# A change to a kernel

A Trainium2 kernel in raw Bass. Each change is traced through the code before it is run; then its result is given, and at the end why.

## The inputs

The reference program's inputs, by name, type and shape:

~~~text
L0_attn_X: float32 [2, 1024, 128]
L0_attn_Wq: float32 [16, 128, 128]
L0_attn_bq: float32 [16, 128]
L0_attn_Wk: float32 [16, 128, 128]
L0_attn_bk: float32 [16, 128]
L0_attn_Wv: float32 [16, 128, 64]
L0_attn_bv: float32 [16, 64]
L0_attn_Wo: float32 [1024, 128]
L0_attn_bo: float32 [128]
L0_attn_gamma: float32 [128]
L0_attn_beta: float32 [128]
L0_attn_lam: float32 []
L0_ffn_index_b: int32 [256]
L0_ffn_index_t: int32 [256]
L0_ffn_sw1: float32 [64, 128]
L0_ffn_sb1: float32 [64]
L0_ffn_sw2: float32 [64, 128]
L0_ffn_sb2: float32 [64]
L0_ffn_sw3: float32 [128, 64]
L0_ffn_sb3: float32 [128]
L0_ffn_s_ln_g: float32 [64]
L0_ffn_s_ln_b: float32 [64]
L0_ffn_sg_w: float32 [1, 128]
L0_ffn_sg_b: float32 [1]
L0_ffn_eg_w: float32 [8, 128]
L0_ffn_eg_b: float32 [8]
L0_ffn_exp_bias: float32 [8]
L0_ffn_ew1: float32 [8, 64, 128]
L0_ffn_eb1: float32 [8, 64]
L0_ffn_ew2: float32 [8, 64, 128]
L0_ffn_eb2: float32 [8, 64]
L0_ffn_ew3: float32 [8, 128, 64]
L0_ffn_eb3: float32 [8, 128]
L0_ffn_sel_ln_g: float32 [64]
L0_ffn_sel_ln_b: float32 [64]
L1_attn_wq_w: float32 [128, 128]
L1_attn_wq_b: float32 [128]
L1_attn_wk_w: float32 [128, 128]
L1_attn_wk_b: float32 [128]
L1_attn_wv_w: float32 [128, 128]
L1_attn_wv_b: float32 [128]
L1_attn_wo_w: float32 [128, 128]
L1_attn_wo_b: float32 [128]
L1_ffn_W_r: float32 [128, 128]
L1_ffn_W_k: float32 [128, 128]
L1_ffn_W_v: float32 [128, 128]
L1_ffn_mu_r: float32 [128]
L1_ffn_mu_k: float32 [128]
~~~

## The kernel

This version passes the check below. Parts that the changes do not touch are left out, as marked.

~~~python
import concourse.bass as bass
from concourse import mybir
from contextlib import ExitStack
F32 = mybir.dt.float32
F16 = mybir.dt.float16
I32 = mybir.dt.int32
ALU = mybir.AluOpType
ACT = mybir.ActivationFunctionType
AX = mybir.AxisListType
B, T, E = 2, 1024, 128
NT = T // 128
TT = B * NT
N = B * T
# ... lines 14 to 17 left out
NX, HE = 8, 64
M = 256
# ... lines 20 to 24 left out
def two_layers(nc, a, out):
    ctx = ExitStack()
    with ctx:
        def sb(name, shape, dt=F32):
            return ctx.enter_context(nc.sbuf_tensor(name, shape, dt))
        def sem(name):
            return ctx.enter_context(nc.semaphore(name))
        PS = ctx.enter_context(nc.psum_tensor("PS", [128, 8, 512], F32))
        OT, MISC = PS[:, 6, :], PS[:, 7, :]
        TRB = PS[:, 6, :]
        x = sb("x", [128, TT, E])
        xT = sb("xT", [128, N])
        t1 = sb("t1", [128, TT, E])
        t2 = sb("t2", [128, TT, E])
        t3 = sb("t3", [128, TT, E])
        yT = sb("yT", [128, N])
        ering = sb("ering", [128, 8, 2, HF])
        eflat = ering[:, :, :, :].rearrange("p a b c -> p (a b c)")
# ... lines 43 to 53 left out
        ident = sb("ident", [128, 128])
        ident16 = sb("ident16", [128, 128], F16)
        ones = sb("ones", [128, 64])
# ... lines 57 to 59 left out
        ew1T = sb("ew1T", [128, NX * HE])
        ew2T = sb("ew2T", [128, NX * HE])
        ew3P = sb("ew3P", [128, NX // 2, E])
        small = sb("small", [128, 320])
        sw3T, gwT = small[0:HE, 0:128], small[:, 128:137]
        sw3B = small[0:HE + 1, 0:128]
# ... lines 66 to 69 left out
        sb12_b = sb("sb12_b", [128, 2 * HE])
        eb1_b = sb("eb1_b", [128, NX * HE])
        eb2_b = sb("eb2_b", [128, NX * HE])
        xb_b = sb("xb_b", [128, NX])
        gb_b = sb("gb_b", [128, 1 + NX])
        wvb_b = sb("wvb_b", [128, E])
        eb9 = sb("eb9", [NX + 1, E])
        cols = sb("cols", [128, 16])
        BO, WOB, MUR, MUK, SLG, SLB, LAM, ZERO, PIDX, OMR, OMK, SEG, SEB = range(13)
        ib_b = sb("ib_b", [128, 2, M], I32)
        icol = sb("icol", [128, 2, 2], I32)
        fb = sb("fb", [128, M])
        fcol = sb("fcol", [128, 2])
# ... lines 83 to 86 left out
        st6 = sb("st6", [128, TT + 2, 6])
        mv = sb("mv", [128, TT + 2, 2])
# ... lines 89 to 92 left out
        rstd = sb("rstd", [128, TT + 2])
        nb = sb("nb", [128, TT])
        wm = sb("wm", [128, 2])
        kw = sb("kw", [128, NX])
        var = sb("var", [128, 2, TT + 2])
# ... lines 98 to 104 left out
        mrow = sb("mrow", [1, N], F16)
        kmask = sb("kmask", [128, TT])
        va = sb("va", [128, TT, E])
        gt = sb("gt", [128, 2, 48])
# ... lines 109 to 115 left out
        E1 = [eflat[:, i * T:i * T + T] for i in range(4)]
        E2 = [eflat[:, (4 + i) * T:(4 + i) * T + T] for i in range(4)]
        PT = [[v.rearrange("p (k q) -> p k q", k=4) for v in pair] for pair in (
            (flat(t2), flat(t3)), (flat(va), acc[:, :, :, :].rearrange("p b s t -> p (b s t)")),
            (r16(16384, 4096).bitcast(F32), r16(20480, 4096).bitcast(F32)))]
        VS = [v.rearrange("p (k c) -> p k c", k=4) for v in (
# ... lines 122 to 132 stand in the diff
        SH, SHh = [upper[:, 1280 + 1024 * i:2304 + 1024 * i].rearrange("p (i h) -> p i h", h=HE) for i in range(2)]
        SE = flat(t3)[:, 0:1024].rearrange("p (i h) -> p i h", h=HE)
        xm = yc[:, 0:M]
        ohT = on[0:NX + 1, 0:M]
        F = osb[:, 0:M].rearrange("p (k c) -> p k c", k=2)
        RB = (osb, rcp)
# ... lines 139 to 142 left out
        QZ = [[t[:, :].bitcast(F16).rearrange("p (g t) -> p g t", g=2) for t in (flat(t1), flat(t2))],
              [r16(16384 + i * 4096, 4096).rearrange("p (g t) -> p g t", g=2) for i in range(2)]]
        hs1 = eflat[:, 2 * HF:3 * HF].bitcast(F16).rearrange("p (i c) -> p i c", i=2)
# ... lines 146 to 174 left out
        s_sub_ok = sem("s_sub_ok")
        s_tr_mm = sem("s_tr_mm")
# ... lines 177 to 192 left out
        s_yt_mm = sem("s_yt_mm")
# ... lines 194 to 199 left out
        s_zt_mm = sem("s_zt_mm")
        s_zt_ev = sem("s_zt_ev")
# ... lines 202 to 206 left out
        s_sel_mm = sem("s_sel_mm")
        s_wm_ok = sem("s_wm_ok")
        s_ln_ok = sem("s_ln_ok")
        s_yn_act = sem("s_yn_act")
        s_x2_act = sem("s_x2_act")
        s_x3_act = sem("s_x3_act")
# ... lines 213 to 218 stand in the diff
        s_gat_mm = sem("s_gat_mm")
        s_gat_ev = sem("s_gat_ev")
        s_m_mm = sem("s_m_mm")
        s_act_a = sem("s_act_a")
        s_act_b = sem("s_act_b")
        s_zs_ok = sem("s_zs_ok")
        s_zst_mm = sem("s_zst_mm")
        s_zst_ev = sem("s_zst_ev")
# ... lines 227 to 288 left out
        def chained(eng, done):
            count = [0]
            def link(ins):
                count[0] += 1
                ins.then_inc(done, 1)
                eng.wait_ge(done, count[0])
            return link
        block = ctx.enter_context(nc.Block())
        last0 = 2 * H0
# ... lines 298 to 312 left out
        def bc(name, n):
            return a[name].rearrange("(o n) -> o n", o=1).to_broadcast([128, n])
# ... lines 315 to 317 left out
        def _(sp):
# ... lines 319 to 321 left out
            def col(i, nme, done, n=128, lo=0):
                sp.dma_start(cols[lo:lo + n, i:i + 1], a[nme].rearrange("(p o) -> p o", o=1)).then_inc(done, 16)
# ... lines 324 to 329 left out
            for k in range(2):
                sp.dma_start(rawf[0:16, 3028 + 128 * k:3156 + 128 * k].rearrange("h (c d) -> h c d", c=2),
                             a["L0_attn_bk"][:, 64 * k:64 * k + 64].unsqueeze(1).to_broadcast([16, 2, 64])).then_inc(s_ld_b, 16)
# ... lines 333 to 335 left out
            sp.dma_start(cols[:, LAM:LAM + 1], a["L0_attn_lam"].rearrange("(o n) -> o n", o=1).to_broadcast([128, 1])).then_inc(s_ld_l0, 16)
            sp.dma_start(wv_s[:, :, :], a["L0_attn_Wv"][0:2].rearrange("h e d -> e h d")).then_inc(s_ld_wv, 16)
            def load_weights():
# ... lines 339 to 347 left out
                sp.dma_start(rawf[:, 2304:2816].rearrange("p (e h) -> p e h", e=NX), a["L0_ffn_ew3"].rearrange("e d h -> d e h")).then_inc(s_ld_w, 16)
                sp.dma_start(rawf[:, 2816:2880], a["L0_ffn_sw3"]).then_inc(s_ld_w, 16)
            def load_rest():
# ... lines 351 to 356 left out
                col(SLG, "L0_ffn_s_ln_g", s_ld_c, HE)
                col(SLB, "L0_ffn_s_ln_b", s_ld_c, HE)
                sp.dma_start(gam_b[:, :], bc("L0_attn_gamma", E)).then_inc(s_ld_c, 16)
                sp.dma_start(bet_b[:, :], bc("L0_attn_beta", E)).then_inc(s_ld_c, 16)
                sp.dma_start(sb12_b[:, 0:HE], bc("L0_ffn_sb1", HE)).then_inc(s_ld_c, 16)
                sp.dma_start(sb12_b[:, HE:2 * HE], bc("L0_ffn_sb2", HE)).then_inc(s_ld_c, 16)
                for row9 in (eb9[8:9, :], small[HE:HE + 1, 0:128]):
                    sp.dma_start(row9, a["L0_ffn_sb3"].rearrange("(o n) -> o n", o=1)).then_inc(s_ld_c, 16)
                for k in range(2):
                    col(SEG, "L0_ffn_sel_ln_g", s_ld_c, HE, HE * k)
                    col(SEB, "L0_ffn_sel_ln_b", s_ld_c, HE, HE * k)
                sp.dma_start(eb1_b[:, :], a["L0_ffn_eb1"].rearrange("e (o h) -> o (e h)", o=1).to_broadcast([128, NX * HE])).then_inc(s_ld_c, 16)
                sp.dma_start(eb2_b[:, :], a["L0_ffn_eb2"].rearrange("e (o h) -> o (e h)", o=1).to_broadcast([128, NX * HE])).then_inc(s_ld_c, 16)
                sp.dma_start(xb_b[:, :], bc("L0_ffn_exp_bias", NX)).then_inc(s_ld_c, 16)
                sp.dma_start(gb_b[:, 0:1], bc("L0_ffn_sg_b", 1)).then_inc(s_ld_c, 16)
                sp.dma_start(gb_b[:, 1:9], bc("L0_ffn_eg_b", NX)).then_inc(s_ld_c, 16)
                sp.dma_start(wvb_b[:, :], bc("L1_attn_wv_b", E)).then_inc(s_ld_c, 16)
                sp.dma_start(eb9[0:NX, :], a["L0_ffn_eb3"]).then_inc(s_ld_c, 16)
                sp.dma_start(ib_b[:, 0, :], bc("L0_ffn_index_b", M)).then_inc(s_ld_c, 16)
                sp.dma_start(ib_b[:, 1, :], bc("L0_ffn_index_t", M)).then_inc(s_ld_c, 16)
# ... lines 377 to 381 left out
            def spread_r(n, half):
# ... lines 383 to 389 left out
                sp.dma_start(RB[n % 2][64 * half:64 * half + 64, :],
                             scr[half:half + 1, :].to_broadcast([64, HF])).then_inc(s_rb_dma[n % 2][half], 16)
# ... lines 392 to 396 left out
            for n in range(-1, last0 + 1):
                h, b = divmod(n, 2)
                own = 0 <= n < last0
# ... lines 400 to 411 left out
                if own and n % 4 == 2 and n + 2 < last0:
# ... lines 413 to 417 left out
                if n + 1 < last0:
                    swap_q(n + 1)
                if n == -1:
                    sp.dma_start(bv_b[:, :], a["L0_attn_bv"].rearrange("h (o d) -> o (h d)", o=1).to_broadcast([128, H0 * D0])).then_inc(s_ld_l0, 16)
# ... lines 422 to 450 left out
            def sums_back1(hf):
# ... lines 452 to 456 left out
                for j in range(4):
                    sp.dma_start(rcp[32 * j:32 * j + 32, :], scr1[j * HF:j * HF + HF].rearrange(
                        "(o q) -> o q", o=1).to_broadcast([32, HF])).then_inc(s_rcp_dma1, 16)
# ... lines 460 to 481 left out
        def _(pool):
            P = nc.gpsimd
            link = chained(pool, s_pool_chain)
            for idt in (ident, ident16):
                link(P.memset(idt[:, :], 0.0))
                P.affine_select(out=idt[:, :], in_=idt[:, :], compare_op=ALU.not_equal, fill=1.0, base=0,
                                pattern=[[-1, 128]], channel_multiplier=1).then_inc(s_ident_ok, 1)
            P.memset(ones[:, :], 1.0).then_inc(s_ones_ok, 1)
            def scale_q(h):
# ... lines 491 to 493 left out
                P.tensor_scalar(wq_s[:, :], wq_raw[:, :], SCALE0, 1.0, ALU.mult, ALU.mult).then_inc(s_wqs_ok, 1)
            def subtract(n, s):
# ... lines 496 to 498 left out
                P.tensor_scalar(e2, e2, rho[:, s:s + 1], 1.0, ALU.mult, ALU.mult).then_inc(s_scl_ok, 1)
                pool.wait_ge(s_scl_ok, q + 1)
                P.tensor_tensor(e1, e1, e2, ALU.subtract).then_inc(s_sub_ok, 1)
# ... lines 502 to 505 left out
            def prepare(n, s):
                if (n, s) == (1, 0):
                    pool.wait_ge(s_ld_c, 16 * N_CONST)
                    link(P.tensor_copy(fi, ib_b[:, :, :]))
                    link(P.tensor_copy(fc, icol[:, :, :]))
                if (n, s) == (1, 1):
                    link(P.tensor_scalar(fb[:, :], fi[:, 0, :], float(T), 1.0, ALU.mult, ALU.mult))
                    link(P.tensor_tensor(fb[:, :], fb[:, :], fi[:, 1, :], ALU.add))
                if (n, s) == (1, 2):
                    link(P.tensor_scalar(fcol[:, :], fc[:, 0, :], float(T), 1.0, ALU.mult, ALU.mult))
                    P.tensor_tensor(fcol[:, :], fcol[:, :], fc[:, 1, :], ALU.add).then_inc(s_idx_ok, 1)
                    pool.wait_ge(s_idx_ok, 1)
                if (n, s) == (1, 3):
                    P.memset(cols[:, ZERO:ZERO + 1], 0.0)
                    link(P.iota(cols[:, PIDX:PIDX + 1], [[0, 1]], base=0, channel_multiplier=1,
                                allow_small_or_imprecise_dtypes=True))
                    pool.wait_ge(s_xt_mm, 4)
                    P.iota(t1[:, :, :].rearrange("p a b -> p (a b)"), [[1, N]], base=0, channel_multiplier=0,
                           allow_small_or_imprecise_dtypes=True).then_inc(s_iota_ok, 1)
                if (n, s) == (1, 5):
                    link(P.memset(row[0:1, :, :], 0.0))
                    for qk in range(2):
                        link(P.tensor_copy(r4(4 * qk)[:, :, :, 0:8],
                                           bias1[0:1, qk, :].rearrange("o (g j d) -> o g j d", g=4, j=4)))
                if (n, s) in ((1, 6), (1, 7)):
                    for qk in range(2):
                        r = s - 5
                        link(P.tensor_copy(r4(4 * qk)[:, :, :, 8 * r:8 * r + 8],
                                           bias1[0:1, qk, :].rearrange("o (g j d) -> o g j d", g=4, j=4)))
                if (n, s) == (2, 0):
                    link(P.memset(r4(0)[:, :, :, 24:25], 1.0))
                    link(P.memset(r4(4)[:, :, :, 25:27], -1.0))
                    signs = row[0:1, 8:10, :].rearrange("o g (j c) -> o g j c", j=4)
                    link(P.memset(signs[:, 0, :, 16:24], -1.0))
                    P.memset(signs[:, 1, :, 8:16], -1.0).then_inc(s_b1_ok, 1)
                if (n, s) == (2, 1):
                    for e in range(NX):
                        P.memset(kw[:, e:e + 1], float(NX - e))
                    link(P.memset(sel[:, :, :], 0.0))
                    for e in range(2):
                        r = slice(HE * e, HE * e + HE)
                        for i in range(4):
                            link(P.tensor_copy(sel[r, i, 2 * i + e:2 * i + e + 1], cols[r, SEB:SEB + 1]))
                    P.tensor_copy(sel[0:HE, 4, 8:9], cols[0:HE, SLB:SLB + 1]).then_inc(s_sel_ok, 1)
                if (n, s) == (2, 3):
                    pool.wait_ge(s_wm_ok, 1)
                    link(P.memset(wqa[:, :, :, :], 0.0))
                if (n, s) in ((2, 4), (2, 5), (2, 6)):
                    for qk in range(2):
                        r = s - 4
                        link(P.tensor_copy(
                            wqa[:, qk, :, :].rearrange("p g (j c) -> p (g j) c", j=4)[:, :, 8 * r:8 * r + 8],
                            wt[:, WQT + qk, :].rearrange("p (h d) -> p h d", d=8)))
                if (n, s) == (2, 7):
                    P.memset(wo1[:, :, :], 0.0).then_inc(s_wqa_ok, 1)
                if (n, s) == (3, 0):
                    link(P.tensor_scalar(gam_b[:, :], gam_b[:, :], OUT_SCALE, 1.0, ALU.mult, ALU.mult))
                    link(P.tensor_scalar(bet_b[:, :], bet_b[:, :], OUT_SCALE, 1.0, ALU.mult, ALU.mult))
                if n == 3 and 1 <= s < 5:
                    pool.wait_ge(s_xn_ok, TT)
                    at = slice(4 * s - 4, 4 * s)
                    P.tensor_tensor(x[:, at, :], x[:, at, :], bet_b[:, :].unsqueeze(1).to_broadcast([128, 4, E]),
                                    ALU.add).then_inc(s_xb_ok, 1)
            scale_q(0)
            for n in range(last0):
                h, b = divmod(n, 2)
                for s in range(8):
                    subtract(n, s)
# ... lines 574 to 581 stand in the diff
                    pool.wait_ge(s_pv1, 30 * (n - 1))
                pool.wait_ge(s_v1_ev, 1)
                P.tensor_copy(vst[:, b, :, :, 0:8], va[:, b * NT:b * NT + NT, 32 * g:32 * g + 32].rearrange(
                    "p k (j d) -> p k j d", j=4)).then_inc(s_stv_ok, 1)
            def weigh1(hf):
                pool.wait_ge(s_rcp_dma1, 64 * (hf + 1))
                if hf > 0:
                    pool.wait_ge(s_y1_mm, hf)
                P.tensor_tensor(on[:, :], osb[:, :], rcp[:, :], ALU.mult).then_inc(s_on1_ok, 1)
            def parts1(hf):
# ... lines 592 to 596 left out
                P.tensor_copy(c4[:, :, 0, :], cmv).then_inc(s_chi1, 1)
                pool.wait_ge(s_chi1, hf + 1)
                P.tensor_tensor(c4[:, :, 1, :], cmv, c4[:, :, 0, :], ALU.subtract).then_inc(s_c_ok1, 1)
            def add_out1(hf):
# ... lines 601 to 605 left out
                P.tensor_tensor(yT[:, at], yT[:, at], yc[:, :], ALU.add).then_inc(s_y1_ok, 1)
# ... lines 607 to 621 left out
            for j in range(3):
                pool.wait_ge(s_om_ok, j + 1)
                at = slice(4 * j, 4 * j + 4)
                P.tensor_tensor(t3[:, at, :], t3[:, at, :], x[:, at, :], ALU.add).then_inc(s_o_ok, 1)
        @block.scalar
        def _(act):
            A = nc.scalar
            roots = [0]
            def root(lo=0, hi=TT):
                roots[0] += 1
                act.wait_ge(s_var_ok, roots[0])
                A.activation(var[:, 1, lo:hi], var[:, 0, lo:hi], ACT.Sqrt).then_inc(s_root_ok, 1)
            def keep_x(i, bank):
                act.wait_ge(s_xt_mm, i + 1)
                A.activation(xT[:, 512 * i:512 * i + 512], PS[:, bank, :], ACT.Copy).then_inc(s_xt_ev, 1)
            def keep_w(i):
                act.wait_ge(s_wprep_mm, i + 1)
                if i == 0:
                    A.activation(sw3T, MISC[0:64, 0:128], ACT.Copy)
                    A.activation(gwT, MISC[:, 128:137], ACT.Copy).then_inc(s_wprep_ev, 1)
# ... lines 642 to 644 left out
                A.activation(dst, MISC, ACT.Copy).then_inc(s_wprep_ev, 1)
            act.wait_ge(s_bias_mm, 1)
            A.activation(bqk[:, :, 0], PS[:, 4, 256:272], ACT.Copy, scale=SCALE0)
            A.activation(bqk[:, :, 1], PS[:, 4, 288:304], ACT.Copy)
            A.activation(bqk[:, :, 2], PS[:, 4, 320:336], ACT.Copy).then_inc(s_bias_ev, 1)
# ... lines 650 to 652 left out
            root(NT, TT)
            def exponent(n, s, p):
# ... lines 655 to 657 left out
                if p == 0:
                    at_least(act, s_tr_mm, 2 * (8 * n + s) - 6)
                A.activation((E1, E2)[p][s % 4], PS[:, bank:bank + 2, :].rearrange("p a b -> p (a b)"), ACT.Exp,
                             bias=nmx[:, 2 * s + p:2 * s + p + 1], scale=1.0,
                             accum_out=sums[:, s, p:p + 1]).then_inc(s_exp, 1)
            def keep_t(n, s, i):
                half = s // 4
                v = 2 * (8 * n + s) + i
                act.wait_ge(s_tr_mm, v + 1)
                if s % 4 == 0 and i == 0:
                    at_least(act, s_pv_mm, n - 1 + half)
                A.activation(PT[(2 * n + half) % 3][i][:, :, (s % 4) * 128:(s % 4) * 128 + 128],
                             TRB.rearrange("p (k q) -> p k q", k=4), ACT.Copy).then_inc(s_tr_ev, 1)
            def high_k(m, part):
# ... lines 672 to 674 left out
                A.activation(KT[m % 2][:, part, 0, :], PS[:, 2, :] if (m, part) == (0, 1) else MISC, ACT.Identity,
                             bias=bqk[:, m // 2, 1 + part:2 + part]).then_inc(s_khi_ok, 1)
            def high_q(m):
                act.wait_ge(s_q_mm, m + 1)
                at_least(act, s_fill, 16 * (m - 1))
                A.activation(QT[m % 2][:, 0, :], PS[:, Q_PAIR:Q_PAIR + 2, :].rearrange("p a b -> p (a b)"),
                             ACT.Identity, bias=bqk[:, m // 2, 0:1]).then_inc(s_qhi_ok, 1)
            for n in range(-1, last0 + 1):
                prv, own, nxt = n >= 1, 0 <= n < last0, n + 1 < last0
                for s in range(8):
# ... lines 685 to 688 left out
                    if s == 2 and n == -1:
# ... lines 690 to 693 left out
                        A.activation(gt[:, 0, 0:1], bqk[:, 0, 0:1], ACT.Exp)
# ... lines 695 to 714 left out
            def shifted(dst, src, lo, done):
                for i in range(lo, lo + NT // 2):
                    ins = A.activation(dst[:, i, :], src(i), ACT.Identity, scale=rstd[:, i:i + 1], bias=nb[:, i:i + 1])
                ins.then_inc(done, 1)
            def zeros(dst):
                act.wait_ge(s_iota_ok, 1)
                return A.activation(dst, cols[:, ZERO:ZERO + 1].to_broadcast([128, 2048]), ACT.Copy)
            def keep_x2(i):
                act.wait_ge(s_x2t_mm, i + 1)
                A.activation(xT[:, 512 * i:512 * i + 512], PS[:, i % 2, :], ACT.Copy).then_inc(s_x2t_ev, 1)
            def keep_z(i):
                act.wait_ge(s_zt_mm, i + 1)
                A.activation(yT[0:64, 512 * i:512 * i + 512], PS[0:64, 2 + i % 2, :], ACT.Identity,
                             scale=cols[0:64, SLG:SLG + 1], bias=cols[0:64, SLB:SLB + 1]).then_inc(s_zt_ev, 1)
            def gate(k):
                act.wait_ge(s_act_a, k)
            for b in range(2):
                lo = NT * b
                root(lo, lo + NT)
# ... lines 734 to 739 stand in the diff
                act.wait_ge(s_ln_ok, 2 * b + 2)
                shifted(va, lambda i: x[:, i, :], lo, s_x2_act)
                if b == 0:
                    keep_x2(0)
                    keep_x2(1)
                    zeros(flat(t2))
            act.wait_ge(s_act_a, 1)
            A.activation(SE[:, 0:NT, :], SH[:, 0:NT, :], ACT.Sigmoid).then_inc(s_act_b, 1)
            act.wait_ge(s_gat_mm, 1)
            A.activation(xm, PS[:, 6, 0:M], ACT.Copy).then_inc(s_gat_ev, 1)
# ... lines 750 to 752 left out
            A.activation(gt[:, :, 0:9], gt[:, :, 0:9], ACT.Sigmoid).then_inc(s_gate_b, 1)
            act.wait_ge(s_gate_a, 2)
            A.activation(gt[:, :, 36:37], gt[:, :, 35:36], ACT.Sigmoid).then_inc(s_gate_b, 1)
            act.wait_ge(s_act_a, 2)
            A.activation(ME[:, :, :, :].rearrange("p k e h -> p (k e h)"), MH[:, :, :, :].rearrange(
                "p k e h -> p (k e h)"), ACT.Sigmoid).then_inc(s_act_b, 1)
            act.wait_ge(s_act_a, 3)
            A.activation(SE[:, NT:TT, :], SH[:, NT:TT, :], ACT.Sigmoid).then_inc(s_act_b, 1)
            keep_z(0)
            keep_z(1)
# ... lines 763 to 775 stand in the diff
            keep_z(3)
            for b in range(2):
                act.wait_ge(s_ln_ok, 5 + b)
                shifted(t3, lambda i: x[:, i, :], NT * b, s_x3_act)
                for i in (2 * b, 2 * b + 1):
                    act.wait_ge(s_x3t_mm, i + 1)
                    A.activation(xT[:, 512 * i:512 * i + 512], PS[:, 4 + i, :], ACT.Copy).then_inc(s_x3t_ev, 1)
            A.activation(gt[:, 0, 0:1], cols[:, ZERO:ZERO + 1], ACT.Exp)
            for i in range(32):
# ... lines 785 to 790 left out
                A.activation(hs1[:, i % 2, :], PS[:, 4 + i % 4, :], ACT.Identity, scale=pcol[:, 8 + qk:9 + qk],
                             bias=pcol[:, 10 + 4 * qk + g:11 + 4 * qk + g]).then_inc(s_p1_x, 1)
            def copy_out1(hf):
# ... lines 794 to 796 left out
                A.activation(osb[:, :], OT, ACT.Copy).then_inc(s_os1_ok, 1)
            def ct_copy1(i):
# ... lines 799 to 801 left out
                A.activation(cts[:, :], CT16[0:8, :], ACT.Copy).then_inc(s_ct_ev1, 1)
            def copy_y1(hf):
                act.wait_ge(s_y1_mm, hf + 1)
                if hf < 4:
                    A.activation(yT[:, hf * HF:hf * HF + HF], MISC, ACT.Identity,
                                 bias=cols[:, WOB:WOB + 1]).then_inc(s_yc1_ok, 1)
# ... lines 808 to 810 left out
                A.activation(yc[:, :], MISC, ACT.Copy).then_inc(s_yc1_ok, 1)
            def open_r(j):
                act.wait_ge(s_r_mm, j + 1)
                A.activation(t1[:, 4 * j:4 * j + 4, :].rearrange("p a b -> p (a b)"), PS[:, BR[j], :],
                             ACT.Sigmoid).then_inc(s_r_ev, 1)
            for n in range(-1, last1 + 1):
                for t in range(32):
# ... lines 818 to 821 left out
                    if 0 <= n < last1:
# ... lines 823 to 827 left out
                        A.activation(ering[:, c % 8, :, :], PS[:, at:at + 2, :], ACT.Exp,
                                     scale=SCALE1).then_inc(s_exps1, 1)
# ... lines 830 to 843 left out
        def _(dve):
            V = nc.vector
            link = chained(dve, s_dve_chain)
            A3 = lambda ap, n: ap.unsqueeze(1).to_broadcast([128, n, ap.shape[1]])
            B3 = lambda ap, w: ap.unsqueeze(2).to_broadcast([128, ap.shape[1], w])
            def stats(tile, lo=0, hi=TT):
                for i in range(lo, hi):
                    ins = V.bn_stats(st6[:, i, :], tile(i))
                link(ins)
                for i in range(lo, hi):
                    ins = V.bn_aggr(mv[:, i, :], st6[:, i, :])
                link(ins)
# ... lines 856 to 864 left out
            def norm_x(lo):
                for i in range(lo, lo + NT):
                    V.tensor_scalar(t1[:, i, :], x[:, i, :], mv[:, i, 0:1], rstd[:, i:i + 1], ALU.subtract,
# ... lines 868 to 873 left out
            stats(lambda i: x[:, i, :], NT, TT)
# ... lines 875 to 877 left out
            def last_tiles(dst, src, lo):
                for i in range(lo + NT // 2, lo + NT):
                    ins = V.tensor_scalar(dst[:, i, :], src(i), mv[:, i, 0:1], rstd[:, i:i + 1], ALU.subtract, ALU.mult)
                return ins
            def weights_of_rows():
                dve.wait_ge(s_idx_ok, 1)
                for k in range(2):
                    ins = V.tensor_scalar(yc[:, k * M:k * M + M], fb[:, :], fcol[:, k:k + 1], None, ALU.is_equal)
                link(ins)
                link(V.reduce_sum(wm[:, :], yc[:, :].rearrange("p (k m) -> p k m", k=2), AX.X))
                V.reciprocal(wm[:, :], wm[:, :]).then_inc(s_wm_ok, 1)
            def constants():
# ... lines 890 to 893 left out
                V.tensor_tensor(eb9[:, :], eb9[:, :], MISC[0:NX + 1, 128:256], ALU.add).then_inc(s_b1_ev, 1)
                for qk in range(2):
                    ins = V.tensor_scalar(pcol[:, 10 + 4 * qk:14 + 4 * qk], pcol[:, 4 * qk:4 * qk + 4],
                                          pcol[:, 8 + qk:9 + qk], None, ALU.mult)
                ins.then_inc(s_pcol_ok, 1)
                V.tensor_scalar(cols[:, OMR:OMR + 1], cols[:, MUR:MUR + 1], -1.0, 1.0, ALU.mult, ALU.add)
                link(V.tensor_scalar(cols[:, OMK:OMK + 1], cols[:, MUK:MUK + 1], -1.0, 1.0, ALU.mult, ALU.add))
# ... lines 901 to 906 left out
            def weigh(n, b, s):
# ... lines 908 to 911 left out
                V.tensor_scalar(rho[:, s:s + 1], sums[:, s, 0:1], rr[:, b, 1, s:s + 1], cols[:, LAM:LAM + 1], ALU.mult,
# ... lines 913 to 930 left out
            def add_out(n):
                at = slice(n % 2 * T, n % 2 * T + T)
                dve.wait_ge(s_y_mm, n + 1)
                if n < 2:
                    dve.wait_ge(s_ld_l0, 48)
                    V.tensor_scalar(yT[:, at], PS[:, Y_PAIR:Y_PAIR + 2, :].rearrange("p a b -> p (a b)"),
                                    cols[:, BO:BO + 1], None, ALU.add).then_inc(s_y_ok, 1)
                    return
                dve.wait_ge(s_y_ok, n - 1)
                V.tensor_tensor(yT[:, at], yT[:, at], PS[:, Y_PAIR:Y_PAIR + 2, :].rearrange("p a b -> p (a b)"),
                                ALU.add).then_inc(s_y_ok, 1)
            def keep_v(v):
# ... lines 943 to 948 left out
                V.tensor_tensor(v_slot(p, b, i), MISC.rearrange("p (k d) -> p k d", k=4),
                                bv_b[:, 128 * p:128 * p + 128].unsqueeze(1).to_broadcast([128, 4, 128]),
                                ALU.add).then_inc(s_v_ev, 1)
            for n in range(-1, last0):
                prv, own, nxt = n >= 1, 0 <= n < last0, n + 1 < last0
                for s in range(8):
# ... lines 955 to 958 left out
                    if s == 0 and 1 <= n <= last0 - 2:
# ... lines 960 to 978 left out
                    if s == 0 and n >= 2:
                        add_out(n - 2)
                    if s == 2 and nxt and own:
                        low_q(n + 1)
                    if (n, s) == (1, 5):
                        weights_of_rows()
                    if (n, s) == (3, 2):
# ... lines 986 to 992 stand in the diff
                shift(lo, hi)
                link(last_tiles(yn, src, lo))
# ... lines 995 to 1001 stand in the diff
                for i in range(lo, hi):
                    ins = V.tensor_scalar(Gm[:, i, :], fb[:, :], float(128 * i), cols[:, PIDX:PIDX + 1], ALU.subtract,
                                          ALU.is_equal)
# ... lines 1005 to 1017 stand in the diff
                link(V.tensor_scalar(r.bitcast(I32), v.bitcast(I32), -0.5, 1597463007.0, ALU.mult, ALU.add))
                for _ in range(3):
                    link(V.tensor_tensor(q, r, r, ALU.mult))
                    link(V.scalar_tensor_tensor(out=q, in0=q, scalar=-0.5, in1=v, op0=ALU.mult, op1=ALU.mult))
                    link(V.scalar_tensor_tensor(out=r, in0=q, scalar=1.5, in1=r, op0=ALU.add, op1=ALU.mult))
            def moments(tile, lo, hi):
                for i in range(lo, hi):
                    ins = V.bn_stats(st6[:, i, :], tile(i))
                link(ins)
                for i in range(lo, hi):
                    ins = V.bn_aggr(mv[:, i, :], st6[:, i, :])
                link(ins)
# ... lines 1030 to 1037 left out
                link(V.tensor_tensor(SHh[:, lo:hi, :], SHh[:, lo:hi, :], SH[:, lo:hi, :], ALU.mult))
            def shared_out(b):
                lo, hi = NT * b, NT * b + NT
                e = SE[:, lo:hi, :]
                dve.wait_ge(s_act_b, (1, 3)[b])
                link(V.tensor_tensor(e, e, SHh[:, lo:hi, :], ALU.mult))
                moments(lambda i: SE[:, i, :], lo, hi)
# ... lines 1045 to 1054 stand in the diff
                            A3(gb_b[:, :], 2), ALU.add).then_inc(s_gate_a, 1)
            dve.wait_ge(s_gate_b, 1)
            link(V.tensor_tensor(gt[:, :, 9:17], gt[:, :, 1:9], A3(xb_b[:, :], 2), ALU.add))
            link(V.reduce_max(gt[:, :, 17:18], gt[:, :, 9:17], AX.X))
            link(V.tensor_tensor(gt[:, :, 18:26], gt[:, :, 9:17], gt[:, :, 17:18].to_broadcast([128, 2, 8]),
                                 ALU.is_equal))
            link(V.tensor_tensor(gt[:, :, 18:26], gt[:, :, 18:26], A3(kw[:, :], 2), ALU.mult))
            link(V.reduce_max(gt[:, :, 17:18], gt[:, :, 18:26], AX.X))
            link(V.tensor_tensor(gt[:, :, 26:34], gt[:, :, 18:26], gt[:, :, 17:18].to_broadcast([128, 2, 8]),
                                 ALU.is_equal))
            link(V.tensor_tensor(gt[:, :, 18:26], gt[:, :, 26:34], gt[:, :, 1:9], ALU.mult))
            link(V.reduce_sum(gt[:, :, 34:35], gt[:, :, 18:26], AX.X))
            V.tensor_tensor(gt[:, :, 35:36], gt[:, :, 34:35], gt[:, :, 0:1], ALU.subtract).then_inc(s_gate_a, 1)
            def e8(v):
                return v.rearrange("p (e c) -> p e c", c=HE)
            sm = PS[:, 2, 0:256].rearrange("p (k c) -> p k c", k=2)
            for k in range(2):
                dve.wait_ge(s_m_mm, 2 + k)
                V.tensor_tensor(MH[:, k, 0:NX, :], e8(PS[:, 4 + k, :]), e8(eb1_b[:, :]), ALU.add)
            dve.wait_ge(s_m_mm, 4)
            V.tensor_tensor(MH[:, :, NX, :], sm[:, :, 0:64], A3(sb12_b[:, 0:64], 2), ALU.add).then_inc(s_act_a, 1)
            for k in range(2):
                dve.wait_ge(s_m_mm, 5 + k)
                V.tensor_tensor(MHh[:, k, 0:NX, :], e8(PS[:, (7, 3)[k], :]), e8(eb2_b[:, :]), ALU.add)
            V.tensor_tensor(MHh[:, :, NX, :], sm[:, :, 64:128], A3(sb12_b[:, 64:128], 2), ALU.add).then_inc(s_m_ev, 1)
            shared_in(1)
            dve.wait_ge(s_m_ev, 1)
            mh, mhh, me = [v.rearrange("p k e h -> p (k e) h") for v in (MH, MHh, ME)]
            link(V.tensor_tensor(mhh, mhh, mh, ALU.mult))
# ... lines 1084 to 1090 stand in the diff
            r9 = rstd[:, :].rearrange("p (k e) -> p k e", k=2)
            link(V.tensor_tensor(r9, r9, gt[:, :, 38:47], ALU.mult))
            link(V.tensor_tensor(me, me, B3(mv[:, :, 0], HE), ALU.subtract))
            V.tensor_tensor(me, me, B3(rstd[:, :], HE), ALU.mult).then_inc(s_zs_ok, 1)
            shared_out(1)
            def add_sum(b, count):
                lo, hi = NT * b, NT * b + NT
                return V.tensor_tensor(x[:, lo:hi, :], x[:, lo:hi, :], PS[:, 2 * b:2 * b + 2, :].rearrange(
                    "p a (i c) -> p (a i) c", c=128), ALU.add)
            dve.wait_ge(s_sh_mm, 1)
            add_sum(0, 1).then_inc(s_t2_ok, 1)
            dve.wait_ge(s_t2_ok, 1)
            for b in range(2):
                dve.wait_ge(s_sc_mm, b + 1)
# ... lines 1105 to 1110 stand in the diff
            link(V.tensor_scalar(kmask[:, :], t3[:, :, 0], 0.0, None, ALU.not_equal))
            dve.wait_ge(s_x3t_ev, 4)
            V.tensor_scalar(mrow[0:1, :], xT[0:1, :], 0.0, MASKED, ALU.is_equal, ALU.mult).then_inc(s_mr_ok, 1)
            for b in range(2):
                V.tensor_copy(vst[:, b, :, :, 8:32],
                              kmask[:, b * NT:b * NT + NT].unsqueeze(2).unsqueeze(3).to_broadcast([128, NT, 4, 24])
                              ).then_inc(s_msk_ok, 1)
            dve.wait_ge(s_v1_mm, 4)
            link(V.tensor_tensor(va[:, :, :], PS[:, 0:4, :].rearrange("p a (i c) -> p (a i) c", c=128),
                                 A3(wvb_b[:, :], TT), ALU.add))
# ... lines 1121 to 1138 left out
            def norm4(j):
# ... lines 1140 to 1144 left out
                for i in range(4 * j, 4 * j + 4):
                    ins = V.tensor_scalar(t1[:, i, :], x[:, i, :], mv[:, i, 0:1], rstd[:, i:i + 1], ALU.subtract,
                                          ALU.mult)
                ins.then_inc(s_x4_ok, 1)
            def mix(j):
# ... lines 1150 to 1155 left out
                for mu, om, dst, done in ((MUK, OMK, flat(t3), s_xk_ok), (MUR, OMR, flat(va), s_xr_ok)):
                    link(V.tensor_scalar(dst[:, lo:hi], xT[:, lo:hi], cols[:, mu:mu + 1], None, ALU.mult))
                    V.scalar_tensor_tensor(out=dst[:, first:hi], in0=xT[:, first - 1:hi - 1], scalar=cols[:, om:om + 1],
                                           in1=dst[:, first:hi], op0=ALU.mult, op1=ALU.add).then_inc(done, 1)
            def square(j):
                at = slice(HF * j, HF * j + HF)
                dve.wait_ge(s_k_mm, j + 1)
                link(V.tensor_scalar(yT[:, at], PS[:, BK[j], :], 0.0, None, ALU.max))
                V.tensor_tensor(yT[:, at], yT[:, at], yT[:, at], ALU.mult).then_inc(s_k2_ok, 1)
            def open_o(j):
# ... lines 1166 to 1168 left out
                ins = V.tensor_tensor(t3[:, at, :], t1[:, at, :], PS[:, BO4[j], :].rearrange("p (i c) -> p i c", c=128),
                                      ALU.mult)
                if j < 3:
                    ins.then_inc(s_om_ok, 1)
                    return
                link(ins)
# ... lines 1175 to 1213 left out
        def _(pe):
            MM = nc.tensor.matmul
            TR = nc.tensor.transpose
            pe.wait_ge(s_ident_ok, 2)
            pe.wait_ge(s_ld_b, 48)
            TR(PS[:, 4, 256:272], rawf[0:16, 2900:3028], ident[0:16, 0:16])
            TR(PS[:, 4, 288:304], rawf[0:16, 3028:3156], ident[0:16, 0:16])
            TR(PS[:, 4, 320:336], rawf[0:16, 3156:3284], ident[0:16, 0:16]).then_inc(s_bias_mm, 1)
            def turn_x(i, bank):
                for k in range(4):
                    pe.wait_ge(s_xn_ok, 4 * i + k + 1)
                    mm = TR(PS[:, bank, k * 128:k * 128 + 128], t1[:, 4 * i + k, :], ident[:, :])
                mm.then_inc(s_xt_mm, 1)
            def turn_w(i):
                if i == 0:
                    pe.wait_ge(s_ld_w, 16 * N_W)
                    pe.wait_ge(s_klo_ok, 4)
                    TR(MISC[0:64, 0:128], rawf[:, 2816:2880], ident[:, :])
                    TR(MISC[:, 128:137], rawf[0:9, 1024:1152], ident[0:9, 0:9]).then_inc(s_wprep_mm, 1)
                    return
                pe.wait_ge(s_wprep_ev, i)
                for j in range(4):
                    at = 128 * ([0, 1, 2, 3], [4, 5, 6, 7], [9, 10, 11, 12], [13, 14, 15, 16], [18, 19, 20, 21])[i - 1][j]
                    mm = TR(MISC[:, 128 * j:128 * j + 128], rawf[:, at:at + 128], ident[:, :])
# ... lines 1238 to 1241 left out
            def scores(n, s, p):
# ... lines 1243 to 1256 left out
                elif v == 7 and n + 1 < last0:
# ... lines 1258 to 1269 left out
            def turn(n, s, i):
                if i == 0:
                    pe.wait_ge(s_sub_ok, 8 * n + s + 1)
                at_least(pe, s_tr_ev, 2 * (8 * n + s) + i)
                for j in range(4):
                    k = 4 * i + j
                    mm = TR(TRB[:, j * 128:j * 128 + 128], E1[s % 4][:, k * 128:k * 128 + 128], ident[:, :])
                mm.then_inc(s_tr_mm, 1)
# ... lines 1278 to 1289 left out
            def to_out(n):
                pe.wait_ge(s_on_ok, n + 1)
                pe.wait_ge(s_ld_wo, 32 * (n // 2 + 1))
                pe.wait_ge(s_exp, min(16 * (n + 2) - 1, 16 * last0))
                if n == last0 - 1:
# ... lines 1295 to 1340 left out
            def turn_y(b):
                pe.wait_ge(s_y_ok, last0 - 1 + b)
                pe.wait_ge(s_exp, 16 * last0)
                for i in range(NT * b, NT * b + NT):
                    mm = TR(tile_of(4 * b)(i), tok(yT, i), ident[:, :])
                    if i % 4 == 3:
                        mm.then_inc(s_yt_mm, 1)
# ... lines 1348 to 1350 left out
            for n in range(-1, last0 + 1):
                prv, own, nxt = n >= 1, 0 <= n < last0, n + 1 < last0
                for s in range(8):
# ... lines 1354 to 1385 left out
                    if s == 7 and 0 <= n <= last0 - 3:
# ... lines 1387 to 1399 left out
                    if (n, s) == (3, 2):
                        pe.wait_ge(s_klo_ok, 2 * (n + 2))
                        pe.wait_ge(s_b1_ok, 1)
                        for i in range(10):
                            mm = MM(MISC[:, i:i + 1], row[0:1, i, :], ones[0:1, 0:1], start=True, stop=True)
                        mm.then_inc(s_b1_mm, 1)
                        pe.wait_ge(s_sel_ok, 1)
                        for i in range(4):
                            MM(MISC[0:NX + 1, 128:256], sel[:, i, :], ew3P[:, i, :], start=(i == 0), stop=False)
                        MM(MISC[0:NX + 1, 128:256], sel[0:HE, 4, :], sw3T, start=False, stop=True).then_inc(s_sel_mm, 1)
                    if n == last0 and s == 2:
                        turn_y(0)
            to_out(last0 - 1)
            def turn_x2(b):
# ... lines 1414 to 1416 left out
                for i in range(NT * b, NT * b + NT):
                    mm = TR(tile_of(0)(i), va[:, i, :], ident[:, :])
                    if i % 4 == 3:
                        mm.then_inc(s_x2t_mm, 1)
            def gather(b):
                pe.wait_ge(s_gm_ok, b + 1)
                pe.wait_ge(s_tr_ev, 16 * last0)
                pe.wait_ge(s_x2_ok, b + 1)
                pe.wait_ge(s_x2_act, b + 1)
                for i in range(NT * b, NT * b + NT):
                    mm = MM(PS[:, 6, 0:M], va[:, i, :], Gm[:, i, :], start=(i == 0), stop=(i == TT - 1))
                if b == 1:
                    mm.then_inc(s_gat_mm, 1)
            def shared_h(b):
                pe.wait_ge(s_x2t_ev, 2 * b + 2)
                pe.wait_ge(s_y_ok, last0)
                for i in range(NT * b, NT * b + NT):
                    mm = MM(tile_of((2, 0)[b])(i), tok(xT, i), wt[:, SW12T, :], start=True, stop=True)
                mm.then_inc(s_h_mm, 1)
            def turn_z(b):
                pe.wait_ge(s_z_ok, b + 1)
                pe.wait_ge(s_m_ev, 1)
                at_least(pe, s_zt_ev, 2 * b)
                for i in range(NT * b, NT * b + NT):
# ... lines 1441 to 1448 stand in the diff
            turn_x2(1)
            pe.wait_ge(s_gat_ev, 1)
            for k in range(2):
                mm = MM(PS[:, 6, M + 9 * k:M + 9 * k + 9], tok(xm, k), gwT, start=True, stop=True)
            mm.then_inc(s_m_mm, 1)
            for k in range(2):
# ... lines 1455 to 1460 left out
                MM(PS[:, (7, 3)[k], :], tok(xm, k), ew2T[:, :], start=True, stop=True).then_inc(s_m_mm, 1)
            shared_h(1)
            turn_z(0)
            pe.wait_ge(s_zt_ev, 2)
            pe.wait_ge(s_h_ev, 2)
            pe.wait_ge(s_one_ok, 1)
# ... lines 1467 to 1472 stand in the diff
                    at = i % 2 * 256 + k * 128
                    mm = TR(PS[:, 4 + i // 2, at:at + 128], ME[:, k, 2 * i:2 * i + 2, :].rearrange("p e h -> p (e h)"),
                            ident[:, :])
# ... lines 1476 to 1483 stand in the diff
            for k in range(2):
                dst = PS[:, 6, k * 128:k * 128 + 128]
                at = slice(k * 128, k * 128 + 128)
                for i in range(4):
                    MM(dst, zsT[:, i, at], ew3P[:, i, :], start=(i == 0), stop=False)
# ... lines 1489 to 1495 stand in the diff
            for i in range(NT):
# ... lines 1497 to 1502 stand in the diff
                for k in range(2):
                    mm = MM(tile_of(2)(i), tok(G2[:, k, :], i), F[:, k, :], start=False, stop=(k == 1))
            mm.then_inc(s_sc_mm, 1)
            for b in range(2):
                pe.wait_ge(s_x3_ok, b + 1)
                pe.wait_ge(s_x3_act, b + 1)
                for i in range(NT * b, NT * b + NT):
                    mm = TR(tile_of(4 + 2 * b)(i), t3[:, i, :], ident[:, :])
# ... lines 1511 to 1515 left out
            def tiles(done, op):
                for i in range(TT):
# ... lines 1518 to 1581 left out
            def spread1(hf):
                pe.wait_ge(s_c_ok1, hf + 1)
                for q in range(4):
                    mm = TR(MISC.bitcast(F16)[0:8, q * 128:q * 128 + 128], c16[:, 8 * q:8 * q + 8], ident16[:, :])
# ... lines 1586 to 1596 left out
            def turn_z1(j):
# ... lines 1598 to 1604 left out
                four(BZ[j], s_z1t_mm, lambda to, i: TR(to, tok(yT, 4 * j + i), ident[:, :]))
            def turn_x4(j):
# ... lines 1607 to 1609 left out
                four(BX[j], s_x4t_mm, lambda to, i: TR(to, t1[:, 4 * j + i, :], ident[:, :]))
# ... lines 1611 to 1617 left out
            def mul_o(j):
# ... lines 1619 to 1621 left out
                four(BO4[j], s_o_mm, lambda to, i: MM(to, tok(yT, 4 * j + i), wt[:, WVV, :], start=True, stop=True))
# ... lines 1623 to 1696 left out
~~~

## The check

Each version is built for the chip and then run in the instruction-level simulator with its race detector on. The run must end, and the outputs must be finite and agree with the reference within bounds. A version can fail by a data race, a semaphore race, a deadlock, NaN or inf, wrong values, a read of memory that it has not written, or a refusal by the build. The simulator fills memory that was never written with NaN and refuses most reads of bytes that still belong to an earlier tile.

## Change 1, to the kernel above

~~~diff
--- before.py
+++ after.py
@@ -122,11 +122,11 @@
             vslot[:, 0:4, :].rearrange("p k c -> p (k c)"), vslot[:, 4:8, :].rearrange("p k c -> p (k c)"),
             r16(12288, 1024).bitcast(F32), r16(13312, 1024).bitcast(F32), r16(14336, 1024).bitcast(F32))]
         rawf = r16(16384, 8192).bitcast(F32)
-        Gm = eflat[:, 0:4096].rearrange("p (i m) -> p i m", m=M)
         G2 = eflat[:, 4096:8192].rearrange("p (k n) -> p k n", n=N)
         yn = acc[:, :, :, :].rearrange("p b s (k c) -> p (b s k) c", c=E)
         lower, upper = r16(0, 8192).bitcast(F32), r16(8192, 8192).bitcast(F32)
-        MH, MHh, ME = [lower[:, 1152 * i:1152 * i + 1152].rearrange("p (k e h) -> p k e h", k=2, e=NX + 1)
+        Gm = lower.rearrange("p (i m) -> p i m", m=M)
+        MH, MHh, ME = [eflat[:, 1152 * i:1152 * i + 1152].rearrange("p (k e h) -> p k e h", k=2, e=NX + 1)
                        for i in range(3)]
         zsT = upper[:, 0:1024].rearrange("p (i m) -> p i m", m=M)
         zmT = upper[0:HE, 1024:1280]
@@ -213,6 +213,8 @@
         s_gm_ok = sem("s_gm_ok")
         s_g2_ok = sem("s_g2_ok")
         s_one_ok = sem("s_one_ok")
+        s_oh_ok = sem("s_oh_ok")
+        s_oh_mm = sem("s_oh_mm")
         s_m_ev = sem("s_m_ev")
         s_t2_ok = sem("s_t2_ok")
         s_f_ok = sem("s_f_ok")
@@ -574,8 +576,6 @@
                     prepare(n, s)
                     if s == 6 and b == 0 and h + 1 < H0:
                         scale_q(h + 1)
-            pool.wait_ge(s_yt_mm, 4)
-            P.memset(yT[HE:HE + 1, :], 1.0).then_inc(s_one_ok, 1)
             def keep_v1(n):
                 g, b = divmod(n, 2)
                 if n >= 2:
@@ -734,6 +734,9 @@
                 act.wait_ge(s_ln_ok, 2 * b + 1)
                 shifted(yn, tile_of(4 * b), lo, s_yn_act)
                 if b == 1:
+                    act.wait_ge(s_yt_mm, 4)
+                    A.activation(yT[HE:HE + 1, :], cols[HE:HE + 1, ZERO:ZERO + 1].to_broadcast([1, N]), ACT.Identity,
+                                 scale=1.0, bias=ones[HE:HE + 1, 0:1]).then_inc(s_one_ok, 1)
                     act.wait_ge(s_pv_mm, last0)
                     zeros(rawf[:, 0:2048])
                 root(lo, lo + NT)
@@ -763,13 +766,15 @@
             act.wait_ge(s_g2_ok, 1)
             zeros(flat(t1))
             zeros(rawf[:, 2048:4096]).then_inc(s_zero_ok, 1)
+            act.wait_ge(s_oh_mm, 1)
+            A.activation(ohT, PS[0:NX + 1, 7, M:2 * M], ACT.Copy)
             for i in range(2):
                 act.wait_ge(s_zst_mm, i + 1)
                 A.activation(zsT[:, 2 * i:2 * i + 2, :].rearrange("p i m -> p (i m)"), PS[:, 4 + i, :], ACT.Identity,
                              scale=cols[:, SEG:SEG + 1], bias=0.0).then_inc(s_zst_ev, 1)
             act.wait_ge(s_zst_mm, 3)
-            A.activation(zmT, PS[0:HE, 7, 0:M], ACT.Identity, scale=cols[0:HE, SLG:SLG + 1], bias=0.0)
-            A.activation(ohT, PS[0:NX + 1, 7, M:2 * M], ACT.Copy).then_inc(s_zst_ev, 1)
+            A.activation(zmT, PS[0:HE, 2, 0:M], ACT.Identity, scale=cols[0:HE, SLG:SLG + 1],
+                         bias=0.0).then_inc(s_zst_ev, 1)
             act.wait_ge(s_eo_mm, 1)
             A.activation(F.rearrange("p k c -> p (k c)"), PS[:, 6, 0:M], ACT.Copy).then_inc(s_f_ok, 1)
             keep_z(2)
@@ -986,7 +991,7 @@
                         constants()
             weigh(last0 - 1, 1, 7)
             add_out(last0 - 2)
-            def add_y(b):
+            def sum_y(b):
                 lo, hi, src = NT * b, NT * b + NT, tile_of(4 * b)
                 dve.wait_ge(s_yt_mm, 2 * b + 2)
                 stats(src, lo, hi)
@@ -995,7 +1000,11 @@
                 dve.wait_ge(s_yn_act, b + 1)
                 link(V.tensor_tensor(yn[:, lo:hi, :], yn[:, lo:hi, :], A3(gam_b[:, :], NT), ALU.mult))
                 link(V.tensor_tensor(x[:, lo:hi, :], x[:, lo:hi, :], yn[:, lo:hi, :], ALU.add))
+            def norm_sum(b):
+                lo, hi = NT * b, NT * b + NT
                 stats(lambda i: x[:, i, :], lo, hi)
+                if b == 0:
+                    add_out(last0 - 1)
                 shift(lo, hi)
                 last_tiles(va, lambda i: x[:, i, :], lo).then_inc(s_x2_ok, 1)
             def one_hot(lo, hi):
@@ -1005,13 +1014,18 @@
                 ins.then_inc(s_gm_ok, 1)
             dve.wait_ge(s_xb_ok, 4)
             dve.wait_ge(s_iota_ok, 1)
-            add_y(0)
+            one_hot(0, NT)
+            one_hot(NT, TT)
+            dve.wait_ge(s_sub_ok, 8 * last0)
+            for k in range(2):
+                ins = V.tensor_scalar(G2[:, k, :], t1[:, :, :].rearrange("p a b -> p (a b)"), fcol[:, k:k + 1], None,
+                                      ALU.is_equal)
+            ins.then_inc(s_g2_ok, 1)
+            sum_y(0)
             normalise(last0 - 1)
-            dve.wait_ge(s_tr_mm, 16 * last0)
-            one_hot(0, NT)
-            add_out(last0 - 1)
-            one_hot(NT, TT)
-            add_y(1)
+            norm_sum(0)
+            sum_y(1)
+            norm_sum(1)
             def inverse(lo, hi):
                 v, r, q = var[:, 0, lo:hi], rstd[:, lo:hi], var[:, 1, lo:hi]
                 link(V.tensor_scalar(v, mv[:, lo:hi, 1], EPS, None, ALU.add))
@@ -1045,10 +1059,6 @@
                 link(V.tensor_tensor(e, e, B3(mv[:, lo:hi, 0], HE), ALU.subtract))
                 V.tensor_tensor(e, e, B3(rstd[:, lo:hi], HE), ALU.mult).then_inc(s_z_ok, 1)
             shared_in(0)
-            for k in range(2):
-                ins = V.tensor_scalar(G2[:, k, :], t1[:, :, :].rearrange("p a b -> p (a b)"), fcol[:, k:k + 1], None,
-                                      ALU.is_equal)
-            ins.then_inc(s_g2_ok, 1)
             shared_out(0)
             dve.wait_ge(s_m_mm, 1)
             V.tensor_tensor(gt[:, :, 0:9], PS[:, 6, M:M + 18].rearrange("p (k c) -> p k c", c=9),
@@ -1084,7 +1094,8 @@
             dve.wait_ge(s_gate_b, 2)
             link(V.tensor_tensor(gt[:, :, 37:38], gt[:, :, 36:37], wm[:, :].unsqueeze(2), ALU.mult))
             V.tensor_tensor(gt[:, :, 38:46], gt[:, :, 26:34], gt[:, :, 37:38].to_broadcast([128, 2, 8]), ALU.mult)
-            link(V.tensor_scalar(gt[:, :, 46:47], gt[:, :, 37:38], -1.0, None, ALU.mult))
+            V.tensor_scalar(gt[:, :, 46:47], gt[:, :, 37:38], -1.0, None, ALU.mult).then_inc(s_oh_ok, 1)
+            dve.wait_ge(s_oh_ok, 1)
             dve.wait_ge(s_act_b, 2)
             link(V.tensor_tensor(me, me, mhh, ALU.mult))
             moments(lambda i: me[:, i, :], 0, 2 * NX + 2)
@@ -1105,6 +1116,8 @@
                 link(add_sum(b, 1))
                 moments(lambda i: x[:, i, :], NT * b, NT * b + NT)
                 shift(NT * b, NT * b + NT)
+                if b == 0:
+                    dve.wait_ge(s_zt_mm, 4)
                 last_tiles(t3, lambda i: x[:, i, :], NT * b).then_inc(s_x3_ok, 1)
             dve.wait_ge(s_x3_ok, 2)
             dve.wait_ge(s_x3_act, 2)
@@ -1441,8 +1454,8 @@
                     mm = TR(tile_of(2)(i)[0:64, :], SE[:, i, :], ident[:, :])
                     if i % 4 == 3:
                         mm.then_inc(s_zt_mm, 1)
+            turn_y(1)
             turn_x2(0)
-            turn_y(1)
             gather(0)
             shared_h(0)
             gather(1)
@@ -1467,6 +1480,10 @@
             for i in range(NT):
                 mm = MM(tile_of(0)(i), yT[0:HE + 1, i * 128:i * 128 + 128], sw3B, start=True, stop=True)
             mm.then_inc(s_sh_mm, 1)
+            pe.wait_ge(s_oh_ok, 1)
+            for k in range(2):
+                mm = TR(PS[0:NX + 1, 7, M + k * 128:M + k * 128 + 128], gt[:, k, 38:47], ident[:, :])
+            mm.then_inc(s_oh_mm, 1)
             pe.wait_ge(s_zs_ok, 1)
             for i in range(4):
                 for k in range(2):
@@ -1476,8 +1493,7 @@
                 if i % 2 == 1:
                     mm.then_inc(s_zst_mm, 1)
             for k in range(2):
-                TR(PS[0:HE, 7, k * 128:k * 128 + 128], ME[:, k, NX, :], ident[:, :])
-                mm = TR(PS[0:NX + 1, 7, M + k * 128:M + k * 128 + 128], gt[:, k, 38:47], ident[:, :])
+                mm = TR(PS[0:HE, 2, k * 128:k * 128 + 128], ME[:, k, NX, :], ident[:, :])
             mm.then_inc(s_zst_mm, 1)
             pe.wait_ge(s_zst_ev, 3)
             pe.wait_ge(s_gate_b, 1)
@@ -1489,7 +1505,6 @@
                 MM(dst, zmT[:, at], sw3T, start=False, stop=False)
                 mm = MM(dst, ohT[:, at], eb9[:, :], start=False, stop=True)
             mm.then_inc(s_eo_mm, 1)
-            turn_z(1)
             pe.wait_ge(s_g2_ok, 1)
             pe.wait_ge(s_t2_ok, 1)
             pe.wait_ge(s_f_ok, 1)
@@ -1497,6 +1512,7 @@
                 for k in range(2):
                     mm = MM(tile_of(0)(i), tok(G2[:, k, :], i), F[:, k, :], start=(k == 0), stop=(k == 1))
             mm.then_inc(s_sc_mm, 1)
+            turn_z(1)
             pe.wait_ge(s_zt_ev, 4)
             for i in range(NT, TT):
                 MM(tile_of(2)(i), yT[0:HE + 1, i * 128:i * 128 + 128], sw3B, start=True, stop=False)
~~~

### Trace

1. The diff in order.
 - `Gm` moves from `eflat[:, 0:4096]` to `lower`; `MH, MHh, ME` move from `lower` to `eflat[:, 0:3456]`.
 - New semaphores `s_oh_ok`, `s_oh_mm`.
 - The GpSimd memset of `yT` row 64 and its wait go; an ACT Identity writes that row and raises `s_one_ok`.
 - ACT copies `ohT` earlier, after `s_oh_mm`; `zmT` now comes from bank 2.
 - `add_y` splits into `sum_y` and `norm_sum`; `add_out(last0 - 1)` sits inside `norm_sum(0)`.
 - `one_hot` and the `G2` compare move ahead of `sum_y(0)`; the wait on `s_tr_mm` goes and one on `s_sub_ok` comes.
 - `gt` column 46 raises `s_oh_ok`; DVE waits `s_zt_mm >= 4` before `t3` tiles.
 - PE: `turn_y(1)` before `turn_x2(0)`; `gt` transposes early; `ME` tail transposes to bank 2; `turn_z(1)` after the first scatter.

2. Does early `Gm` in `lower` (r16 0:8192) hit live data? Printed r16 users before `Gm` are 12288 and up (V slots) and 16384 and up (PT, rawf). What attention puts below 12288 is in left-out lines. DVE writes `Gm` after `weigh(last0-1, 1, 7)`, which consumes `sums[:, 7]`, so the last score products precede it if the left-out wait is on the exponents. No printed line shows a reader of `lower` after that point. Later, `gather` reads `Gm`, and MH no longer writes there. No fault is shown.

3. Is `G2` (eflat 4096:8192) written while E2 is alive? E2 slots are `(4+i)*T`, exactly that range. The Pool engine reads them in `subtract`, whose last instruction raises `s_sub_ok`, 8 per n, total `8 * last0`. The new `dve.wait_ge(s_sub_ok, 8 * last0)` covers it. PE `turn` reads only E1. The compare reads the iota in `t1` after `s_iota_ok`; ACT's `zeros(flat(t1))` still waits `s_g2_ok`. `fcol` is behind `s_idx_ok`, already waited in `weights_of_rows`. Closed.

4. MH, MHh, ME end at column 3 * 1152 = 3456, below 4096, so `G2` is untouched. They lie on E1. DVE first writes MH after `s_m_mm >= 2`; PE issues that after `gather`, which waits `s_tr_ev >= 16*last0`. Every E1 read has ended. Later `hs1` covers columns 1024:1536 on MH and MHh. ACT reaches it after the x3 transposes, behind DVE's multiply through `s_zs_ok` and the eo and sc stages. Closed.

5. Which banks does `tile_of` address? `keep_z` reads `2 + i % 2`, and the x3 evacuation reads `4 + i` for base `4 + 2*b`; so tiles wrap every 8. `turn_y(1)` uses banks 4 and 5, `turn_x2` 0 and 1, `turn_z` 2 and 3, the second half of the scatter 2 and 3.

6. Does the new DVE/PE/ACT order close a cycle?
 - DVE: `sum_y(0)` needs `s_yt_mm >= 2` from `turn_y(0)`, which needs `s_y_ok >= last0 - 1`; `add_out(last0 - 2)` has given it.
 - `normalise(last0-1)` gives `s_on_ok`, then PE `to_out(last0-1)` gives `s_y_mm`.
 - `norm_sum(0)` calls `add_out(last0-1)`, giving `s_y_ok = last0`, then PE `turn_y(1)` passes to 4.
 - `shift` and `last_tiles` give `s_x2_ok = 1`; ACT gives `s_x2_act = 1`; `turn_x2(0)` runs, ACT `keep_x2`.
 - ACT with b = 1 then waits `s_yt_mm >= 4`, already met.
 A left-out wait sits in `to_out` under `n == last0 - 1`. If it named `s_x2_ok` there would be a cycle, but nothing printed says so. The printed chain runs through.

7. Are the statistics kept intact? `add_out` between `stats` and `shift` writes `yT`, not `st6`, `mv` or `var`. The order of `shift` calls, hence `s_ln_ok`, is unchanged: 1 and 2 for b = 0, 3 and 4 for b = 1.

8. The row of ones. ACT writes `yT[64:65, :]` as 1.0 * 0 + 1. The input `cols[ZERO]` is cleared before `s_iota_ok`, which `zeros(flat(t2))` in b = 0 already waited for. `ones[64:65, 0:1]` was set much earlier on the same Pool queue. All `turn_y` transposes reading `yT` end at `s_yt_mm = 4`. `keep_z` writes rows 0:64 only. The operands start at partition 64 with one partition each. The Pool engine lost its wait, but the printed `keep_v1` waits `s_v1_ev` and `weigh1` waits `s_rcp_dma1`, both later. Closed.

9. `gt` transposes. Two DVE instructions write columns 38:46 and 46:47; the second increments. The Trainium skill states that VectorE's queue is strict FIFO, so the increment follows both. PE writes bank 7 columns 256:512; its last reader was the MHh add before `s_m_ev`, which `turn_z(0)` waited. ACT copies to `ohT` after `s_oh_mm`. Could ACT block PE? PE needs `s_zt_ev >= 2`, given by `keep_z(0)` and `keep_z(1)` earlier on ACT. `s_oh_ok` needs `s_gate_b >= 2`, also earlier. No cycle.

10. Is `ohT` visible to the expert output product without its own increment? It precedes three ACT instructions with increments; PE waits `s_zst_ev >= 3`, whose last comes after it in ACT's strict FIFO. There are still 3 increments: two `zsT`, one `zmT`.

11. Bank 2 for `zmT`. Earlier bank 2 readers are DVE `sm` (ended by `s_m_ev`) and `keep_z(0)` (PE waits `s_zt_ev >= 2`). PE writes 64 x 256 there, ACT reads it at `s_zst_mm >= 3`, and PE waits for evacuation before going on. DVE's `add_sum(0, 1)` reads banks 0 and 1 meanwhile. No bank is shared.

12. Late `turn_z(1)`. It reads SE tiles 8..15, `t3` columns 512:1024. DVE's `last_tiles(t3, .., 0)` writes tiles 4..7, the same columns. The added wait `s_zt_mm >= 4` for b = 0 orders that; 2 + 2 increments reach 4. ACT's `shifted(t3)` tiles 0..3 cover SE tiles 0..7, read by `turn_z(0)`. ACT's `keep_z(2)` and `keep_z(3)` also precede it. `turn_z(1)` depends on `s_z_ok = 2`, given before the DVE wait, so no cycle. PE then waits `s_zt_ev >= 4` before the `start=True` products in banks 2 and 3. Closed.

13. Forecast: a pass is likely. The riskiest new accesses are `turn_z(1)` against the `t3` tiles, closed by `dve.wait_ge(s_zt_mm, 4)`, and `Gm` in `lower`, whose earlier tenant is only partly visible. A race on `lower`, or a cycle through the left-out wait in `to_out`, remains the residual risk.

Verdict before the run: it passes the check (chance of passing: 77 in 100).

### Result

The version passed the check. It also gave the right result on a Trainium2 chip.

## Why change 1 passed

A near version failed with a data race:

~~~text
RaceCondition: Single-core race (core 0)
WRITE(t3) without proper synchronization with prior op READ(t3) which is PE instruction #6201, but this WRITE is only synchronized with PE instructions through #6200.
Prior Instruction I-18489 :  PE Matmult wait:S[s_zt_ev]>=2 out=[dt.float32@PS_set+1024:[[4096, 64], [1, 128]]] in=[dt.float32@ident_set:[[128, 128], [1, 128]], dt.float32@t3_set+512:[[2048, 128], [1, 64]]] start_tensor_calc=True stop_tensor_calc=True is_transpose=True tile_size=(128, 64) tile_position=(0, 0) 
[cut]
~~~

From that version to this one:

~~~diff
--- before.py
+++ after.py
@@ -1117,4 +1117,6 @@
                 moments(lambda i: x[:, i, :], NT * b, NT * b + NT)
                 shift(NT * b, NT * b + NT)
+                if b == 0:
+                    dve.wait_ge(s_zt_mm, 4)
                 last_tiles(t3, lambda i: x[:, i, :], NT * b).then_inc(s_x3_ok, 1)
             dve.wait_ge(s_x3_ok, 2)
~~~

The easiest place to break was `turn_z(1)`, now issued after the first scatter. It transposes `SE` tiles 8 to 15, which are columns 512:1024 of `flat(t3)`. `last_tiles(t3, ..., 0)` on DVE writes 128-wide tiles 4 to 7, the same columns.

Before the change, `turn_z(1)` stood ahead of the scatter. `dve.wait_ge(s_sc_mm, b + 1)` at b = 0 therefore also covered its reads, because the Trainium skill's tensor-engine page says MATMULs complete in program order. After the move that increment precedes the reads. `dve.wait_ge(s_zt_mm, 4)` now orders the write, since `turn_z(0)` and `turn_z(1)` raise two increments each.

The near version lacks only this wait. Its message names a PE transpose with `S[s_zt_ev]>=2` reading `t3_set+512`, 64 wide, into `PS_set+1024`, which is bank 2: the first tile of `turn_z(1)`. The WRITE was synchronized only through PE #6200, which is likely the last scatter matmul carrying `s_sc_mm`, while the read is #6201. The message prints no DVE instruction; the code makes `last_tiles` at b = 0 the likely writer. The deciding rule comes from the code and the message: an increment covers no read issued after it.

The trace in hindsight. The forecast was right. Step 12 decided it: it found the shared columns 512:1024, counted 2 + 2 increments, and named the added wait that the near version lacks. Step 2 rested on left-out lines for earlier tenants of `lower`, and step 6 on the left-out wait in `to_out`; the simulator pass settles both doubts for the checker, showing no race on `lower` and no deadlock. The right result on the chip shows that its run also ended and gave correct values.

To carry over. When PE reads are moved past the matmul whose increment another engine waits on before overwriting the same buffer through an alias, check that a later increment, raised after those reads, is waited on before the write.
